# A change to a kernel

A Trainium2 kernel in raw Bass for eight cores. Each change is traced through the code before it is run; then its result is given, and at the end why.

## The inputs

From the reference program:

~~~python
kernel_name = 'mk_adaln_d2_jaxref_r8_e6a54d'
~~~

The reference program's inputs, by name, type and shape, before any split over the cores:

~~~text
L0_attn_x: float32 [8, 512, 128]
L0_attn_W_qkv: float32 [128, 384]
L0_attn_b_qkv: float32 [384]
L0_attn_W_out: float32 [128, 128]
L0_attn_b_out: float32 [128]
L0_ffn_gate_w: float32 [8, 128]
L0_ffn_rms_w: float32 [128]
L0_ffn_W1: float32 [8, 352, 128]
L0_ffn_W2: float32 [8, 352, 128]
L0_ffn_W3: float32 [8, 128, 352]
L0_c: float32 [8, 128]
L0_wmod: float32 [128, 768]
L1_attn_Wq: float32 [128, 128]
L1_attn_bq: float32 [128]
L1_attn_Wk: float32 [128, 128]
L1_attn_bk: float32 [128]
L1_attn_Wv: float32 [128, 1024]
L1_attn_bv: float32 [1024]
L1_attn_gamma: float32 [128]
L1_attn_beta: float32 [128]
L1_ffn_w_gate: float32 [352, 128]
L1_ffn_w_up: float32 [352, 128]
L1_ffn_w_down: float32 [128, 352]
L1_c: float32 [8, 128]
L1_wmod: float32 [128, 768]
~~~

## The kernel

This version passes the check below. Parts that the changes do not touch are left out, as marked.

~~~python
import math
from contextlib import ExitStack
import concourse.bass as bass
from concourse import mybir
F32 = mybir.dt.float32
F32R = mybir.dt.float32r
BF16 = mybir.dt.bfloat16
U32 = mybir.dt.uint32
ALU = mybir.AluOpType
ACT = mybir.ActivationFunctionType
AX = mybir.AxisListType
CORES = 8
P = 128
S, D = 512, 128
TB = S // P
E, DE = 8, 352
EH = E // 2
# ... lines 18 to 28 stand in the diff
        self.dk = D // heads
        self.rows = 2 + 3 * self.dk + (2 if causal else 0)
        self.block = 32 if self.rows <= 32 else 64
        self.per = P // self.block
        self.tiles = heads // self.per
        self.groups = heads // 4
# ... lines 35 to 48 stand in the diff
        k, c = self.units[u][-1]
        return c + S - self.first_query(k)
# ... lines 51 to 60 left out
        last = len(self.score_tiles) - 1
        for s in range(self.tiles):
            for n, tile in enumerate(self.score_tiles):
                order.append(("S", s, *tile))
# ... lines 65 to 85 left out
        heads = range(s * self.per, (s + 1) * self.per)
# ... lines 87 to 100 left out
        self.banks, self.count, self.ready, self.read, self.kinds = banks, len(read), ready, read, kinds
# ... lines 102 to 107 left out
        which = self.n % self.slots.count
        self.bank, self.read = self.slots.banks[:, which, :], self.slots.read[which]
# ... lines 110 to 113 left out
    def wait_ready(self, engine):
        engine.wait_ge(self.slots.ready, self.n + 1)
    def wait_read(self, engine):
        engine.wait_ge(self.read, self.n // self.slots.count + 1)
def columns(half):
    return slice(S // 2 * half, S // 2 * (half + 1))
def wait(engine, semaphore, value):
    if value > 0:
        engine.wait_ge(semaphore, value)
def wait_all(engine, waits):
    for semaphore, value in waits:
        engine.wait_ge(semaphore, value)
class Steps:
    def __init__(self, engine, semaphore):
        self.engine, self.semaphore, self.n = engine, semaphore, 0
# ... lines 129 to 134 left out
        self.nc, self.zeros, self.ready = nc, zeros, ready
    def keep(self, pe, bank, columns):
        pe.wait_ge(self.ready, 1)
        for first in range(0, columns, BANK):
            n = min(BANK, columns - first)
            self.nc.tensor.matmul(bank[:, 0:n], self.zeros[:, 0:P], self.zeros[:, 0:n], start=True, stop=True)
def spread(row, blocks=TB):
# ... lines 142 to 144 left out
        last = nc.vector.bn_stats(stats[:, t, :], source(t))
    steps.then(last)
    for t in blocks:
        last = nc.vector.bn_aggr(mv[:, t, :], stats[:, t, :])
# ... lines 149 to 151 left out
        last = nc.vector.tensor_scalar(out[:, t, :], source[:, t, :], mv[:, t, 0:1], rstd[:, t:t + 1],
                                       ALU.subtract, ALU.mult)
# ... lines 154 to 163 left out
    def wait(self, dve, asked):
        dve.wait_ge(self.rstd_ready, asked)
    def gpsimd(self, pool, out, variance):
        self.given += 1
        pool.wait_ge(self.var_ready, self.given)
        self.nc.gpsimd.tensor_tensor(out, variance, self.power[:, 0:variance.shape[-1]], ALU.pow)\
            .then_inc(self.rstd_ready, 1)
def modulated_norm(nc, dve, steps, rstds, out, source, stats, mv, rstd, mods, blocks):
# ... lines 172 to 174 left out
        last = nc.vector.scalar_tensor_tensor(out[:, t, :], source[:, t, :], mv[:, t, 0:1], mods[:, 1, :],
                                              ALU.subtract, ALU.mult)
    steps.then(last)
    rstds.wait(dve, asked)
    for t in blocks:
# ... lines 180 to 185 stand in the diff
class Quantizer:
    STEPS, SIZE = 8, 4
# ... lines 188 to 226 left out
class AttentionPhase:
    def __init__(self, nc, sb, sem, att, shared, w):
        self.nc, self.att, self.shared, self.w = nc, att, shared, w
# ... lines 230 to 233 left out
        self.vaug = sb(f"{name}_vaug", [P, TB, att.heads, SPARE])
# ... lines 235 to 241 stand in the diff
    def transposed(self, h, u):
        att = self.att
        s, i = divmod(h, att.per)
        return (s * len(att.units) + u) * att.per + i
    def transposed_bank(self, n):
        banks, last = self.shared["banks"], self.transposed(self.att.heads - self.att.per, 0)
        if n < last + T_BANKS:
# ... lines 249 to 268 stand in the diff
            slot = self.slot(kind, *k)
# ... lines 270 to 273 left out
                pe.wait_ge(sem["hn_ready"], k[0] + 1)
# ... lines 275 to 294 left out
                pe.wait_ge(sem["max_ready"], k[0] + 1)
# ... lines 296 to 307 left out
        if kind in ("QB", "KB"):
            part = columns(k[0])
            last = nc.tensor.matmul(bank[:, part], w["wqk"][:, int(kind == "KB"), :], hT[:, part],
# ... lines 311 to 340 stand in the diff
                                        sh["identr"][:, :], start=True, stop=True)
        if kind == "T":
            h, u = k
            n = self.transposed(h, u)
# ... lines 345 to 362 stand in the diff
            if kb == 0:
                self.slot("V", 0).wait_read(pe)
# ... lines 365 to 371 stand in the diff
                                        pt[:, g % 2, h, c:c + S - first], start=kb == 0, stop=kb == TB - 1)
            if kb == TB - 1:
# ... lines 374 to 385 left out
                        last = nc.tensor.matmul(out[:, r], ot[:, r:S:8], w["heads"][:, r, a, :, :],
                                                start=True, stop=True)
# ... lines 388 to 394 left out
        if kind in self.KINDS:
            slot.made(last)
    def scalar(self, act, kind, *k):
        nc, att, sh, w, sem = self.nc, self.att, self.shared, self.w, self.sem
# ... lines 399 to 406 left out
        if kind in ("QB", "KB"):
# ... lines 408 to 411 left out
            bias = w["bqk"][:, side:side + 1]
            part = columns(k[0])
            nc.scalar.activation(sh["parts"][:, side, 0, part], slot.bank[:, part], ACT.Identity, bias=bias)\
                .then_inc(sem["high_ready"], 1)
        if kind == "Q":
            slot = self.slot(kind, *k)
            slot.wait_ready(act)
            nc.scalar.activation(sh["qs"][:, k[0], :], slot.bank, ACT.Identity, bias=w["q_rows"][:, k[0]:k[0] + 1])\
                .then_inc(slot.read, 1)
# ... lines 421 to 428 stand in the diff
            n = self.transposed(h, u)
            g = h // 4
            act.wait_ge(sem["t_ready"], n + 1)
# ... lines 432 to 436 left out
                .then_inc(sem["p_ready"], 1)
# ... lines 438 to 450 left out
    def vector(self, dve, kind, *k):
        nc, att, sh, w, sem = self.nc, self.att, self.shared, self.w, self.sem
        qs, ks = sh["qs"], sh["ks"]
        dk = att.dk
        if kind in ("QB", "KB", "V", "S", "M", "OT", "P2") or kind == "K" and att.causal:
# ... lines 456 to 458 left out
        if kind in ("QB", "KB"):
            side = int(kind == "KB")
            dve.wait_ge(sem["high_ready"], len(HALVES) * (1 - side) + k[0] + 1)
            part = columns(k[0])
            nc.vector.scalar_tensor_tensor(sh["parts"][:, side, 1, part], bank[:, part], w["bqk"][:, side:side + 1],
# ... lines 464 to 471 stand in the diff
                last = nc.vector.tensor_tensor(
                    self.vaug[:, t, :, 0:dk], bank[:, t * D:(t + 1) * D].rearrange("p (h d) -> p h d", d=dk),
# ... lines 474 to 484 stand in the diff
                self.slot("S", s, *tile).wait_read(dve)
            parts = self.maxparts[:, s % 2, :, :].rearrange("p q (h r) -> p q h r", h=4)[:, :, 0:4:4 // att.per, :]
            if s == 0:
                wait_all(dve, w["maxparts_ready"])
            nc.vector.tensor_copy(parts[:, :, :, 0], self.max[:, s, :, :]).then_inc(sem["max_chain"], 1)
            dve.wait_ge(sem["max_chain"], s + 1)
            nc.vector.tensor_tensor(parts[:, :, :, 1], self.max[:, s, :, :], parts[:, :, :, 0].bitcast(F32),
                                    ALU.subtract).then_inc(sem["max_ready"], 1)
# ... lines 493 to 495 left out
        if kind == "OT":
# ... lines 497 to 511 left out
            nc.vector.tensor_tensor(dst.rearrange("p q (h d) -> p q h d", d=dk), o[:, :, :, 0:dk],
                                    r.unsqueeze(3).broadcast_to(list(r.shape) + [dk]), ALU.mult)\
                .then_inc(slot.read, 1)
        if kind == "P2":
            wait_all(dve, w["x_biased"])
# ... lines 517 to 534 stand in the diff
        banks = shared["banks"]
        self.up, self.gate, self.down, self.misc = banks[:, 0:3, :], banks[:, 3:6, :], banks[:, 6, :], banks[:, 7, :]
# ... lines 537 to 544 left out
        self.which = sb("moe_which", [P, TB, 8], U32)
        self.whichf = sb("moe_whichf", [P, TB, 2])
        self.gap, self.half = sb("moe_gap", [P, TB]), sb("moe_half", [P, TB])
# ... lines 548 to 552 left out
        self.sem = {n: sem(f"moe_{n}") for n in (
            "chain", "h_ready", "yn_ready", "yT_ready", "y_high_ready", "y_low_ready", "turned", "routed",
            "gap_ready", "half_ready", "gh_chain", "x_gh_ready", "ug_ready", "silu_ready", "hid_ready",
            "down_ready", "down_read")}
    def down_bank(self, e, t):
        return self.misc if e == E - 1 and t < TB // 2 else self.down
    def tensor(self, pe, fp4):
        nc, w, sem, ident = self.nc, self.w, self.sem, self.shared["ident"]
# ... lines 561 to 566 left out
        def expert(e):
            pe.wait_ge(w["low_ready"], e + 1)
            for c in range(3):
# ... lines 570 to 572 left out
                for out, k in ((self.up, 0), (self.gate, 1)):
                    for p, (weight, y) in enumerate(((w["high"], self.y_high), (w["low"], self.y_high),
# ... lines 575 to 577 left out
                        last = nc.tensor.matmul(out[0:CH[c], n % 3, :], weight[:, k, col:col + CH[c]], y[:, :],
                                                start=p == 0, stop=p == 2)
# ... lines 580 to 586 stand in the diff
            else:
                pe.wait_ge(fp4.read, 3)
# ... lines 589 to 614 left out
        nc, w, sem = self.nc, self.w, self.sem
# ... lines 616 to 637 left out
        nc, w, sem, X = self.nc, self.w, self.sem, self.shared["X"]
        mods = w["mods"]
# ... lines 640 to 645 left out
        for half in HALVES:
# ... lines 647 to 651 left out
        for half, n in zip(HALVES, asked):
# ... lines 653 to 715 left out
    def gpsimd(self, pool):
        nc, sem, X, mods = self.nc, self.sem, self.shared["X"], self.w["mods"]
        self.w["rstd"].gpsimd(pool, self.rstd[:, 0, :], self.mv[:, 0, :, 1])
        for half in HALVES:
            part = slice(half[0], half[-1] + 1)
            self.w["rstd"].gpsimd(pool, self.rstd[:, 1, part], self.mv[:, 1, part, 1])
        pool.wait_ge(sem["h_ready"], 1)
        nc.gpsimd.tensor_tensor(self.gh[:, :, :], self.h[:, :, :], spread(mods[:, 2, :]), ALU.mult)\
            .then_inc(sem["gh_chain"], 1)
        pool.wait_ge(sem["gh_chain"], 1)
        nc.gpsimd.tensor_tensor(X[:, :, :], X[:, :, :], self.gh[:, :, :], ALU.add).then_inc(sem["x_gh_ready"], 1)
class Fp4Weights:
    NAMES = ("wg", "wu", "wd")
    def __init__(self, nc, sb, sem, shared, w, bank):
        self.nc, self.shared, self.w, self.bank = nc, shared, w, bank
        self.quantize = Quantizer(nc, lambda n, *a: sb("w4_" + n, *a), sem("w4_quantized"), 3 * D)
        self.turned, self.read = sem("w4_turned"), sem("w4_read")
# ... lines 733 to 739 left out
        raw, ident = self.w[self.NAMES[n] + "_raw"], self.shared["ident"]
# ... lines 741 to 753 left out
        w, bank = self.w[self.NAMES[n]], self.bank
# ... lines 755 to 761 left out
class Fp4Phase:
    HB = 2
    def __init__(self, nc, sb, sem, shared, w, attention):
        self.nc, self.shared, self.w, self.attention = nc, shared, w, attention
        HB = self.HB
# ... lines 767 to 777 left out
        self.sem = {n: sem(f"f_{n}") for n in (
            "chain", "stored")}
    def slot(self, *task):
        return Slot(self.shared["slots"], "c", *task)
    def half(self, h):
        return range(self.HB * h, self.HB * (h + 1))
    def tensor(self, pe, kind, k, n=0):
        nc, w, sem, ident = self.nc, self.w, self.sem, self.shared["ident"]
        if kind not in ("XT", "GU", "GV", "TR", "DN"):
            return
        slot = self.slot(kind, k)
        bank = slot.bank
# ... lines 790 to 823 left out
    def scalar(self, act, kind, k, n=0):
        nc, sem = self.nc, self.sem
# ... lines 826 to 829 left out
        if kind not in ("XT", "GU", "TR"):
# ... lines 831 to 833 left out
        slot = self.slot(kind, k)
# ... lines 835 to 852 left out
        nc, w, X, blocks = self.nc, self.w, self.shared["X"], self.half(k)
        part = slice(blocks[0], blocks[-1] + 1)
        attn, mods = self.shared["attn"][:, part, :], w["mods"]
# ... lines 856 to 879 left out
    def vector(self, dve, kind, k, n=0):
        nc, w, sem, X = self.nc, self.w, self.sem, self.shared["X"]
# ... lines 882 to 912 left out
    def gpsimd(self, pool, kind, k, n=0):
        if kind == "F1" and n == 3:
            part = slice(self.HB * k, self.HB * (k + 1))
            self.w["rstd"].gpsimd(pool, self.rstd[:, part], self.mv[:, part, 1])
    def sync(self, sp, out):
        for k in range(TB // self.HB):
            self.slot("DN", k).wait_read(sp)
            part = slice(self.HB * k, self.HB * (k + 1))
            sp.dma_start(out.rearrange("(t p) d -> p t d", p=P)[:, part, :], self.shared["X"][:, part, :])\
                .then_inc(self.sem["stored"], 16)
        sp.wait_ge(self.sem["stored"], 16 * (TB // self.HB))
def adaln_two_layers(nc, i, out):
    L0, L1 = Attention("a", 16, True), Attention("c", 8, False)
    early = [("HT", 0), ("HT", 1), ("KB", 0), ("KB", 1), ("QB", 0), ("QB", 1), ("K", 0)]
# ... lines 927 to 934 stand in the diff
    norm = [[("F1", k, n) for n in range(Fp4Phase.NORM + Quantizer.STEPS)] for k in range(2)]
# ... lines 936 to 944 left out
    first = [hidden[t][n] for n in range(Quantizer.STEPS) for t in range(2)]
# ... lines 946 to 952 left out
    with ExitStack() as ctx:
        def sb(n, shape, dt=F32):
            return ctx.enter_context(nc.sbuf_tensor(n, shape, dt))
        def sem(n):
            return ctx.enter_context(nc.semaphore(n))
        banks = ctx.enter_context(nc.psum_tensor("banks", [P, 8, BANK], F32))[:, :, :]
        layers = [("a", a_tasks), ("c", c_tasks)]
        slots = [Slots(banks[:, 0:S_BANKS, :], sem("scores_ready"), [sem(f"scores{n}_read") for n in range(S_BANKS)],
                       ("KB", "S", "GU", "GV", "TR"), layers),
                 Slots(banks[:, 6:8, :], sem("misc_ready"), [sem(f"misc{n}_read") for n in range(2)],
                       ("MC", "MOD", "HT", "QB", "Q", "K", "V", "M", "OT", "P1", "P2", "XT", "DN"), layers)]
# ... lines 964 to 975 stand in the diff
        zeros_bf16 = sb("zeros_bf16", [P, BANK], BF16)
        clock = sh["clock"] = Clock(nc, zeros_bf16, sem("zeros_bf16_ready"))
        modcol = sb("modcol", [P, 2])
        mods = sb("mods", [P, 4, 3, D])
        modrows_dram = nc.dram_tensor("modrows_dram", (12 * D,), F32).ap()
        cT, csilu = sb("cT", [P, 2, 1]), sb("csilu", [P, 2, 1])
        loaded = {n: sem(f"{n}_loaded") for n in
                  ("x", "c", "wmod0", "wmod1", "first", "places", "second", "small", "w12_first",
# ... lines 984 to 990 stand in the diff
        preloaded = sb("preloaded", [P, 4])
        def layer_weights(n):
            return {"wqk": sb(f"{n}_wqk", [P, 2, D]), "bqk": sb(f"{n}_bqk", [P, 2]),
                    "places": sb(f"{n}_places", [P, 2, 2, P], F32R), "q_rows": sb(f"{n}_q_rows", [P, 4]),
# ... lines 995 to 998 left out
        c["heads"] = sb("c_heads", [P, 8, 2, 2, L1.dk + 1])
# ... lines 1000 to 1005 left out
        C = AttentionPhase(nc, sb, sem, L1, dict(sh), c)
        with ExitStack() as until_moe:
            def msb(n, shape, dt=F32):
                return until_moe.enter_context(nc.sbuf_tensor(n, shape, dt))
            m = {"raw": msb("w12_raw", [P, 2, EH * DE]), "high": msb("w12_high", [P, 2, E * DE], F32R),
                 "low": msb("w12_low", [P, 2, E * DE], F32R), "w3": msb("w3", [P, 3, E, D])}
            with ExitStack() as first:
                def fsb(n, shape, dt=F32):
                    return first.enter_context(nc.sbuf_tensor(n, shape, dt))
                a_pt = fsb("a_pt", [P, 2, 4, L0.columns])
                A = AttentionPhase(nc, fsb, sem, L0, dict(sh, pt=a_pt), a)
# ... lines 1017 to 1019 left out
                a["k_rows"] = fsb("a_k_rows", [P, S])[:, :]
            with ExitStack() as second:
                def ssb(n, shape, dt=F32):
                    return second.enter_context(nc.sbuf_tensor(n, shape, dt))
# ... lines 1024 to 1026 left out
                wv_wide, bv_wide = ssb("wv_wide", [P, 8 * D]), ssb("bv_wide", [P, 8 * D])
                c_places_raw = ssb("c_places_raw", [P, 2, 2, P])
                fp4_weights = Fp4Weights(nc, ssb, sem, sh, f, moe.misc)
        C.shared["pt"] = sb("c_pt", [P, 2, 4, L1.columns])
# ... lines 1031 to 1047 stand in the diff
        m.update(small, mods=mods[:, 1], small_loaded=loaded["small"], SMALL=SMALL, low_ready=ready["low"],
                 w3_scaled=ready["w3"])
# ... lines 1050 to 1052 left out
        row = lambda v: v.rearrange("(a n) -> a n", a=1).broadcast_to([P, v.shape[0]])
# ... lines 1054 to 1062 left out
        block = ctx.enter_context(nc.Block())
        @block.sync
        def _(sp):
            sp.dma_start(X[:, :, :], i["x"].rearrange("(t p) d -> p t d", p=P)).then_inc(loaded["x"], 16)
            for dst, src in ((sh["ident"][:, :], i["ident"]), (a["wqk"][:, :, :], i["a_wqk"]),
# ... lines 1068 to 1075 stand in the diff
                sp.dma_start(dst, src).then_inc(loaded["second"], 16)
            for n, src in enumerate(("W1T", "W2T")):
                sp.dma_start(m["raw"][:, n, :], i[src][:, 0:EH * DE]).then_inc(loaded["w12_first"], 16)
            for k in range(3):
                sp.dma_start(m["w3"][0:CH[k], k, :, :], i["W3T"][k * P:k * P + CH[k]]).then_inc(loaded["w3"], 16)
            for dst, src in ((small["router"][:, :], i["routerT"]), (small["rms"][:, :], column(i["rms_w"])),
                             (small["iota"][:, :], i["iota"])):
                sp.dma_start(dst, src).then_inc(loaded["small"], 16)
            for dst, src in ((c["wqk"][:, :, :], i["c_wqk"]), (c["bqk"][:, :], i["c_bqk"]),
# ... lines 1085 to 1091 stand in the diff
                        sp.dma_start(m["raw"][:, n, :], i[src][:, EH * DE:]).then_inc(loaded["w12_second"], 16)
            x_updated.wait_read(sp)
            sp.wait_ge(ready["raw_zeros"], 2)
            for n, src in (("wg_raw", i["w_gate"]), ("wu_raw", i["w_up"])):
                for k in range(3):
                    sp.dma_start(f[n][0:CH[k], k * D:(k + 1) * D], src[k * P:k * P + CH[k], :])\
                        .then_inc(loaded["raw"], 16)
            sp.dma_start(f["wd_raw"][:, :], i["w_down"]).then_inc(loaded["raw"], 16)
            for dst, src in ((wv_wide[:, :], i["Wv"]), (bv_wide[:, :], row(i["bv"])),
# ... lines 1101 to 1108 stand in the diff
            def zeros(n, phase):
                dk = phase.att.dk
                nc.gpsimd.memset(phase.maxparts[:, :, :, :].bitcast(F32), 0.0).then_inc(ready[f"{n}_zeros"], 1)
                nc.gpsimd.memset(phase.vaug[:, :, :, dk + 1:SPARE], 0.0).then_inc(ready[f"{n}_zeros"], 1)
                nc.gpsimd.memset(phase.vaug[:, :, :, dk], 1.0).then_inc(ready[f"{n}_zeros"], 1)
            def low(pool, e):
                cols, raw = slice(e * DE, (e + 1) * DE), slice(e % EH * DE, (e % EH + 1) * DE)
                pool.wait_ge(ready["high"], e + 1)
                nc.gpsimd.tensor_tensor(m["low"][:, :, cols], m["raw"][:, :, raw],
                                        m["high"][:, :, cols].bitcast(F32), ALU.subtract).then_inc(ready["low"], 1)
# ... lines 1119 to 1127 stand in the diff
                        Slot(slots, "a", "MOD", n).wait_read(pool)
                    rows = mods[0:1, :, :, :]
# ... lines 1130 to 1143 left out
                if kind == "WO":
                    pool.wait_ge(loaded["mods"], 16)
                    pool.wait_ge(loaded["second"], 16 * SECOND)
                    gate = mods[:, 0, 2, :]
# ... lines 1148 to 1150 left out
                    pool.wait_ge(A.sem["hn_ready"], len(HALVES))
                    nc.gpsimd.tensor_tensor(X[:, :, :], X[:, :, :], spread(a["bo"][:, :]), ALU.add)\
# ... lines 1153 to 1163 stand in the diff
                nc.gpsimd.memset(f[n][:, :], 0.0).then_inc(ready["raw_zeros"], 1)
            moe.gpsimd(pool)
# ... lines 1166 to 1172 stand in the diff
            nc.gpsimd.tensor_copy(c["places"][:, :, :, :], c_places_raw[:, :, :, :]).then_inc(ready["c_places"], 1)
            ones = sh["ident"][:, :].rearrange("p (t a c) -> p a t c", t=2, a=2)
            gate = mods[:, 2, 2, :].rearrange("p (r d) -> p r d", d=L1.dk)
# ... lines 1176 to 1180 left out
                nc.gpsimd.tensor_copy(c["heads"][:, :, :, t, L1.dk],
                                      ones[:, :, t, L1.dk].unsqueeze(1).broadcast_to([P, 8, 2]))\
# ... lines 1183 to 1195 left out
        def _(dve):
# ... lines 1197 to 1205 left out
            for kind, *k in a_tasks:
                if kind == "MC":
                    slot = Slot(slots, "a", kind, *k)
                    slot.wait_ready(dve)
                    nc.vector.tensor_copy(modcol[:, 0:1], slot.bank[:, 0:1])
# ... lines 1211 to 1217 stand in the diff
            def later(dve, e):
                if e == 6:
                    dve.wait_ge(loaded["c_second"], 16 * C_SECOND)
# ... lines 1221 to 1234 left out
                normalize(nc, hn, hn, C.mv, C.rstd, half).then_inc(C.sem["hn_ready"], 1)
# ... lines 1236 to 1274 left out
        def _(pe):
            for kind, *k in a_tasks:
                if kind in ("MC", "MOD"):
# ... lines 1278 to 1286 left out
                    else:
                        n, half = divmod(k[0], 2)
# ... lines 1289 to 1293 left out
                else:
                    if kind == "V":
                        pe.wait_ge(loaded["second"], 16 * SECOND)
                    A.tensor(pe, kind, *k)
            moe.tensor(pe, fp4_weights)
            for kind, *k in c_tasks:
                (fp4 if kind in FP4_KINDS else C).tensor(pe, kind, *k)
def kernel(**inputs):
    import ml_dtypes
    import numpy as np
# ... lines 1304 to 1310 stand in the diff
        for side, parts in enumerate(((0, 0, 1), (0, 1, 0))):
            for n, part in enumerate(parts):
                for head in range(att.per):
                    for j in range(att.dk):
                        out[:, head, j, side, part, head, 2 + n * att.dk + j] = 1.0
        return out.reshape(P, 2, 2, P)
    def query_rows(att):
        out = np.zeros((att.per, att.block, att.tiles), np.float32)
        if att.causal:
            for h in range(att.heads):
                slope = np.float32(2.0 ** (-0.5 * (h + 1)))
                mantissa, exponent = math.frexp(slope)
                high = math.ldexp(round(mantissa * 2 ** 12), exponent - 12)
                out[h % att.per, att.rows - 2:att.rows, h // att.per] = high, slope - high
        return out.reshape(P, att.tiles)
    def key_rows(att, tokens):
        out = np.zeros((att.per, att.block, tokens), np.float32)
# ... lines 1328 to 1334 stand in the diff
    later = np.triu(np.full((P, P), -1e30, np.float32), 1)
# ... lines 1336 to 1342 stand in the diff
        "W3T": lay(x["L0_ffn_W3"].transpose(2, 0, 1)), "wmod0": x["L0_wmod"], "wmod1": x["L1_wmod"],
        "c_wqk": pair(x["L1_attn_Wq"], x["L1_attn_Wk"]), "c_bqk": pair(x["L1_attn_bq"], x["L1_attn_bk"]),
# ... lines 1345 to 1353 stand in the diff
    nc = bacc.Bacc("TRN2", target_bir_lowering=False)
# ... lines 1355 to 1361 left out
~~~

## The check

Each version is built for the chip and then run in the instruction-level simulator with its race detector on. The run must end, and the outputs must be finite and agree with the reference within bounds. A version can fail by a data race, a semaphore race, a deadlock, NaN or inf, wrong values, a read of memory that it has not written, or a refusal by the build. The simulator fills memory that was never written with NaN and refuses most reads of bytes that still belong to an earlier tile.

## Change 1, to the kernel above

~~~diff
--- before.py
+++ after.py
@@ -18,11 +18,12 @@
 CH = [128, 128, 96]
 FP4 = 16
 SPARE = 32
+BANDS = 3
 HALVES = (range(0, TB // 2), range(TB // 2, TB))
 BANK = 512
 S_BANKS, T_BANKS = 3, 2
 RING = S_BANKS + T_BANKS
-HEAD_KEYS = 12
+SUMS = 2 * S_BANKS
 class Attention:
     def __init__(self, name, heads, causal):
         self.name, self.heads, self.causal = name, heads, causal
@@ -35,14 +36,16 @@
         self.scale = 1.0 / math.sqrt(self.dk)
         self.keep = {"MC": 13 * BANK, "HT": 38 * BANK, "M": 4 * BANK, "KB": 2 * BANK, "K": 2 * BANK, "Q": BANK,
                      "S": [0] * self.tiles if causal else [2 * BANK, 0, 0, 0]}
-        self.tile_heads = [min(self.per, BANK // self.keys(q)) for q in range(TB)]
-        self.score_tiles = [(q, i) for q in reversed(range(TB)) for i in range(0, self.per, self.tile_heads[q])]
+        self.score_rows = [[(3, 0)], [(2, 0)], [(1, 0), (0, 256)]] if causal else [[(q, 0)] for q in reversed(range(TB))]
+        self.score_tiles = [(n, i) for n in range(len(self.score_rows)) for i in range(self.per)]
         self.units = [[(0, 0)], [(1, 0)], [(2, 0), (3, 256)]] if causal else [[(k, 0)] for k in range(TB)]
         starts = [sum(self.width(v) for v in range(u)) for u in range(len(self.units))]
         self.starts, self.columns = starts, starts[-1] + self.width(len(self.units) - 1)
         self.place = {k: (u, starts[u] + c) for u, unit in enumerate(self.units) for k, c in unit}
     def keys(self, q):
         return P * (q + 1) if self.causal else S
+    def masked_score(self, s, i, q):
+        return s * TB * self.per + (self.per * (TB - 1 - q) + i if q > 1 else 2 * self.per + 2 * i + 1 - q)
     def first_query(self, k):
         return P * k if self.causal else 0
     def width(self, u):
@@ -180,6 +183,7 @@
         last = nc.vector.scalar_tensor_tensor(out[:, t, :], out[:, t, :], rstd[:, t:t + 1], mods[:, 0, :],
                                               ALU.mult, ALU.add)
     return last
+LOWEST = -3.0e38
 BELOW = 1.0 - 2.0 ** -22
 LEAD = 2.0 ** 22 - 2.0
 WHOLES = 2.0 ** 23 + 8.0
@@ -235,7 +239,7 @@
         self.maxparts = shared["maxparts"]
         self.max = sb(f"{name}_negmax", [P, att.tiles, TB, att.per])
         self.sem = {n: sem(f"{name}_{n}") for n in (
-            "keys0_placed", "keys1_placed", "hn_ready", "high_ready", "max_chain", "max_ready", "t_ready", "p_ready",
+            "masked", "hn_ready", "high_ready", "max_chain", "max_ready", "t_ready", "p_ready",
             "pv_ready", "ot_ready", "rec_ready")}
     def slot(self, *task):
         return Slot(self.shared["slots"], self.att.name, *task)
@@ -249,20 +253,13 @@
             return banks[:, S_BANKS + n % T_BANKS, :], n + 1 - T_BANKS
         j = (n - last) % RING
         return banks[:, S_BANKS + (last + j) % T_BANKS if j < T_BANKS else j - T_BANKS, :], n + 1 - RING
-    def wait_placed(self, engine, s):
-        engine.wait_ge(self.sem[f"keys{s % 2}_placed"], 16 * self.att.per * (s // 2 + 1))
-    def wait_staging(self, engine, s):
-        wait_all(engine, self.w["k_rows_ready"])
-        if s >= 2:
-            self.wait_placed(engine, s - 2)
-        if s == 2:
-            self.slot("S", 0, *self.att.score_tiles[-1]).wait_ready(engine)
-    def head_keys(self, h):
-        return self.shared["head_keys"][:, h % HEAD_KEYS, :]
+    def head_rows(self, h):
+        first = h % self.att.per * self.att.block
+        return slice(first, first + self.att.rows)
     KINDS = ("HT", "QB", "KB", "Q", "K", "V", "S", "M", "OT", "P1", "P2")
     def tensor(self, pe, kind, *k):
         nc, att, sh, w, sem = self.nc, self.att, self.shared, self.w, self.sem
-        ident, identb = sh["ident"], sh["identb"]
+        ident = sh["ident"]
         qs, hT, pt, pv = sh["qs"], sh["hT"], sh["pt"], sh["pv"]
         dk = att.dk
         if kind in self.KINDS:
@@ -311,30 +308,25 @@
                                     start=True, stop=True)
         if kind in ("Q", "K"):
             side, rows = int(kind == "K"), slice(32 * k[0], 32 * (k[0] + 1))
+            bands = att.causal and kind == "Q"
             for part in range(2):
                 last = nc.tensor.matmul(bank, w["places"][rows, side, part, :], sh["parts"][rows, side, part, :],
-                                        start=part == 0, stop=part == 1)
+                                        start=part == 0, stop=part == 1 and not bands)
+            if bands:
+                rows = slice(rows.start, rows.start + BANDS)
+                last = nc.tensor.matmul(bank, sh["bands"][rows, 0:P], sh["bands"][rows, P:P + S], start=False, stop=True)
         if kind == "V":
             for t in range(TB):
                 last = nc.tensor.matmul(bank[:, t * D:(t + 1) * D], hT[:, t * P:(t + 1) * P], w["wv"][:, :],
                                         start=True, stop=True)
         if kind == "S":
-            s, q, first = k
+            s, n, i = k
             self.slot("Q", s).wait_read(pe)
-            keys, alone = att.keys(q), s == 0 and att.tile_heads[q] == 1
-            if alone:
-                self.slot("K", 0).wait_read(pe)
-            else:
-                self.wait_placed(pe, s)
-            for j in range(att.tile_heads[q]):
-                i = first + j
-                rows = slice(i * att.block, i * att.block + att.rows) if alone else slice(0, P)
-                source = sh["ks"][:, 0, :] if alone else self.head_keys(s * att.per + i)
-                last = nc.tensor.matmul(bank[:, j * keys:(j + 1) * keys], qs[rows, s, q * P:(q + 1) * P],
-                                        source[rows, 0:keys], start=True, stop=not att.causal)
-                if att.causal:
-                    last = nc.tensor.matmul(bank[:, (j + 1) * keys - P:(j + 1) * keys], identb[:, :],
-                                            sh["mask"][:, 0, :], start=False, stop=True)
+            self.slot("K", s).wait_read(pe)
+            rows = self.head_rows(i)
+            for q, c in att.score_rows[n]:
+                last = nc.tensor.matmul(bank[:, c:c + att.keys(q)], qs[rows, s, q * P:(q + 1) * P],
+                                        sh["ks"][rows, s, 0:att.keys(q)], start=True, stop=True)
         if kind == "M":
             for q in range(TB):
                 last = nc.tensor.matmul(bank[:, q * P:(q + 1) * P], self.maxparts[:, k[0] % 2, q, :],
@@ -345,18 +337,19 @@
             s = h // att.per
             if h % att.per == 0 and u == 0:
                 self.slot("M", s).wait_read(pe)
-                if s == 0:
-                    self.wait_placed(pe, 0)
             bank, before = self.transposed_bank(n)
             wait(pe, sem["p_ready"], before)
+            rows = self.head_rows(h)
             for kb, c in att.units[u]:
                 first = att.first_query(kb)
-                last = nc.tensor.matmul(bank[:, c:c + S - first],
-                                        self.head_keys(h)[:, kb * P:(kb + 1) * P], qs[:, s, first:S],
-                                        start=True, stop=not att.causal)
                 if att.causal:
-                    last = nc.tensor.matmul(bank[:, c:c + P], identb[:, :], sh["mask"][:, 1, :],
-                                            start=False, stop=True)
+                    banded = slice(rows.start, rows.stop + BANDS)
+                    last = nc.tensor.matmul(bank[:, c:c + P], sh["ks"][banded, s, kb * P:(kb + 1) * P],
+                                            qs[banded, s, first:first + P], start=True, stop=True)
+                    first, c = first + P, c + P
+                if first < S:
+                    last = nc.tensor.matmul(bank[:, c:c + S - first], sh["ks"][rows, s, kb * P:(kb + 1) * P],
+                                            qs[rows, s, first:S], start=True, stop=True)
             last.then_inc(sem["t_ready"], 1)
         if kind == "PV":
             g, kb = k
@@ -365,7 +358,10 @@
                 wait_all(pe, w["vaug_ready"])
                 wait(pe, sem["ot_ready"], g)
             u, c = att.place[kb]
-            pe.wait_ge(sem["p_ready"], self.transposed(4 * g + 3, u) + 1)
+            if att.causal:
+                pe.wait_ge(sem["masked"], TB * g + kb + 1)
+            else:
+                pe.wait_ge(sem["p_ready"], self.transposed(4 * g + 3, u) + 1)
             first = att.first_query(kb)
             for h in range(4):
                 last = nc.tensor.matmul(pv[SPARE * h:SPARE * (h + 1), first:S], self.vaug[:, kb, 4 * g + h, :],
@@ -421,8 +417,8 @@
         if kind == "K" and not att.causal:
             slot = self.slot(kind, *k)
             slot.wait_ready(act)
-            self.wait_staging(act, k[0])
-            nc.scalar.activation(sh["ks"][:, k[0] % 2, :], slot.bank, ACT.Identity, bias=w["k_rows"])\
+            wait_all(act, w["k_rows_ready"])
+            nc.scalar.activation(sh["ks"][:, k[0], :], slot.bank, ACT.Identity, bias=w["k_rows"])\
                 .then_inc(slot.read, 1)
         if kind == "T":
             h, u = k
@@ -464,8 +460,8 @@
                                            sh["parts"][:, side, 0, part].bitcast(F32), ALU.add, ALU.subtract)\
                 .then_inc(slot.read, 1)
         if kind == "K" and att.causal:
-            self.wait_staging(dve, k[0])
-            nc.vector.tensor_tensor(ks[:, k[0] % 2, :], bank, w["k_rows"], ALU.add).then_inc(slot.read, 1)
+            wait_all(dve, w["k_rows_ready"])
+            nc.vector.tensor_tensor(ks[:, k[0], :], bank, w["k_rows"], ALU.add).then_inc(slot.read, 1)
         if kind == "V":
             wait_all(dve, w["bv_ready"])
             for t in range(TB):
@@ -474,11 +470,18 @@
                     w["bv"][:, :].rearrange("p (h d) -> p h d", d=dk), ALU.add)
             last.then_inc(slot.read, 1)
         if kind == "S":
-            s, q, first = k
-            heads, keys = att.tile_heads[q], att.keys(q)
-            nc.vector.tensor_reduce(self.max[:, s, q, first:first + heads],
-                                    bank[:, 0:heads * keys].rearrange("p (h k) -> p h k", h=heads),
-                                    AX.X, ALU.max, negate=True).then_inc(slot.read, 1)
+            s, n, i = k
+            for q, c in att.score_rows[n]:
+                keys, top = att.keys(q), self.max[:, s, q, i:i + 1]
+                sums = sh["sums"][:, att.masked_score(s, i, q) % SUMS, 0:keys]
+                if att.causal:
+                    if (s, n, i) == (0, 0, 0):
+                        wait_all(dve, w["mask_ready"])
+                    last = nc.vector.tensor_tensor_reduce(sums, bank[:, c:c + keys],
+                                                          sh["mask"][:, S - keys:S], 1.0, LOWEST, ALU.add, ALU.max, top)
+                else:
+                    last = nc.vector.tensor_reduce(top, bank[:, c:c + keys], AX.X, ALU.max)
+            last.then_inc(slot.read, 1)
         if kind == "MP":
             s = k[0]
             for tile in att.score_tiles:
@@ -517,18 +520,16 @@
             part = slice(att.blocks(*k)[0], att.blocks(*k)[-1] + 1)
             nc.vector.tensor_tensor(sh["X"][:, part, :], sh["X"][:, part, :],
                                     bank.rearrange("p (t d) -> p t d", t=TB)[:, part], ALU.add).then_inc(slot.read, 1)
-    def sync(self, sp, kind, *k):
-        if kind == "K":
-            att, sh, s = self.att, self.shared, k[0]
-            self.slot("K", s).wait_read(sp)
-            if s == 0:
-                wait_all(sp, self.w["keys_zero"])
-            wait(sp, self.sem["t_ready"], len(att.units) * ((s + 1) * att.per - HEAD_KEYS))
-            for i in range(att.per):
-                rows = slice(i * att.block, (i + 1) * att.block)
-                sp.dma_start(self.head_keys(s * att.per + i)[rows, :].bitcast(F32),
-                             sh["ks"][rows, s % 2, :].bitcast(F32))\
-                    .then_inc(self.sem[f"keys{s % 2}_placed"], 16)
+    def gpsimd(self, pool, kind, *k):
+        if kind == "T" and self.att.causal and k[0] % 4 == 3:
+            att, (h, u) = self.att, k
+            g = h // 4
+            pool.wait_ge(self.sem["p_ready"], self.transposed(h, u) + 1)
+            for kb, c in att.units[u]:
+                start = att.starts[u] + c
+                p = self.shared["pt"][:, g % 2, :, start:start + P]
+                self.nc.gpsimd.affine_select(p, p, [[0, 4], [1, P]], ALU.is_ge, 0.0, base=0, channel_multiplier=-1)\
+                    .then_inc(self.sem["masked"], 1)
 class MoePhase:
     def __init__(self, nc, sb, sem, shared, w):
         self.nc, self.shared, self.w = nc, shared, w
@@ -580,7 +581,7 @@
                 last.then_inc(sem["ug_ready"], 1)
         def finish(e):
             if e == 0:
-                pe.wait_ge(w["w3_scaled"], 3)
+                pe.wait_ge(w["w3_scaled"], 6)
             pe.wait_ge(sem["hid_ready"], 3 * (e + 1))
             if e < E - 1:
                 wait(pe, sem["down_read"], e)
@@ -927,8 +928,9 @@
     between = {
         (0, 1): [("Q", 1), ("HIGH", 0), ("LOW", 0)], (0, 2): [("K", 1)],
         (0, 3): [("MOD", 1), ("HIGH", 1), ("LOW", 1)], (0, 5): [("MOD", 2), ("HIGH", 2), ("LOW", 2)],
-        (0, 7): [("MOD", 3), ("HIGH", 3), ("LOW", 3)], (0, 9): [("V", 0)], (0, 10): [("GATES", 0)], (1, 1): [("WO", 0)],
-        (2, 10): [("W3", 0), ("W3", 1), ("W3", 2)]}
+        (0, 7): [("MOD", 3), ("HIGH", 3), ("LOW", 3)], (0, 9): [("V", 0)], (0, 10): [("GATES", 0)], (2, 1): [("WO", 0)],
+        (2, 4): [("W3", 0, 0)], (2, 7): [("W3", 0, 1)], (2, 10): [("W3", 1, 0)],
+        (3, 1): [("W3", 1, 1)], (3, 4): [("W3", 2, 0)], (3, 7): [("W3", 2, 1)]}
     a_tasks = L0.tasks([("MC", 0)] + early + [("Q", 0), ("MOD", 0)], between)
     a_tasks += [("P1", 0), ("P1", 1), ("P2", 0), ("P2", 1)]
     c_tasks = L1.tasks(early + [("Q", 0)], {(0, 1): [("K", 1), ("Q", 1)], (0, 4): [("V", 0)]})
@@ -964,12 +966,11 @@
         X = sb("X", [P, TB, D])
         sh = {
             "slots": slots, "banks": banks, "pv": banks[:, 5, :], "X": X,
-            "ident": sb("ident", [P, P]), "identb": sb("identb", [P, P], BF16), "identr": sb("identr", [P, P], F32R),
-            "mask": sb("mask", [P, 2, P], BF16),
+            "ident": sb("ident", [P, P]), "identr": sb("identr", [P, P], F32R),
+            "mask": sb("mask", [P, S]), "bands": sb("bands", [P, P + S], BF16), "sums": sb("sums", [P, SUMS, S], BF16),
             "hn": sb("hn", [P, TB, D]), "hT": sb("hT", [P, S]),
             "parts": sb("parts", [P, 2, 2, S], F32R), "maxparts": sb("maxparts", [P, 2, TB, P], F32R),
-            "qs": sb("qs", [P, 4, S], F32R), "ks": sb("ks", [P, 2, S], F32R),
-            "head_keys": sb("head_keys", [P, HEAD_KEYS, S], F32R),
+            "qs": sb("qs", [P, 4, S], F32R), "ks": sb("ks", [P, 4, S], F32R),
             "ot": sb("ot", [P, S]), "rec": sb("rec", [P, 16]), "attn": sb("attn", [P, TB, D]),
         }
         power = sb("power", [P, TB])
@@ -984,7 +985,7 @@
                    "w12_second", "w3", "raw", "c_first", "c_second", "mods")}
         ready = {n: sem(f"{n}_ready") for n in
                  ("silu", "a_places", "c_places", "a_scaled", "c_scaled", "modrows", "wo", "x_biased", "fold",
-                  "a_zeros", "c_zeros", "a_keys_zero", "c_keys_zero", "c_heads", "raw_zeros", "high",
+                  "a_zeros", "c_zeros", "mask_zeros", "c_heads", "raw_zeros", "high",
                   "low", "w3", "wd")}
         ln_chain, mod_chain, modrows_stored = sem("ln_chain"), sem("mod_chain"), sem("modrows_stored")
         out_chain = sem("out_chain")
@@ -1031,17 +1032,16 @@
         fp4 = Fp4Phase(nc, sb, sem, sh, f, C)
         FIRST, PLACES, SECOND, SMALL, RAW, C_FIRST, C_SECOND = 3, 5, 4, 3, 7, 4, 5
         a.update(ident_ready=[(loaded["first"], 16 * FIRST)], qk_ready=[(ready["a_scaled"], 2)],
-                 places_ready=[(ready["a_places"], 1)],
+                 places_ready=[(ready["a_places"], 1), (loaded["places"], 16 * PLACES)],
                  k_rows_ready=[(loaded["places"], 16 * PLACES)],
                  v_ready=[(loaded["second"], 16 * SECOND)], bv_ready=[(loaded["second"], 16 * SECOND)],
-                 keys_zero=[(ready["a_keys_zero"], 1)],
+                 mask_ready=[(loaded["places"], 16 * PLACES), (ready["mask_zeros"], 1)],
                  vaug_ready=[(ready["a_zeros"], 3)], maxparts_ready=[(ready["a_zeros"], 3)],
                  out_ready=[(ready["wo"], 1)], x_biased=[(ready["x_biased"], 1)],
                  affine=(modcol[:, 1:2], modcol[:, 0:1]), affine_ready=[])
         c.update(ident_ready=[], qk_ready=[(ready["c_scaled"], 2)], places_ready=[(ready["c_places"], 1)],
                  k_rows_ready=[(loaded["c_first"], 16 * C_FIRST)],
                  v_ready=[(ready["fold"], 2)], bv_ready=[(ready["fold"], 2)],
-                 keys_zero=[(ready["c_keys_zero"], 1)],
                  heads_ready=[(ready["c_heads"], 4)],
                  vaug_ready=[(ready["c_zeros"], 3)], maxparts_ready=[(ready["c_zeros"], 3)],
                  affine=(c["gamma"][:, 0:1], c["beta"][:, 0:1]), affine_ready=[(loaded["c_second"], 16 * C_SECOND)])
@@ -1068,8 +1068,8 @@
                              (a["bqk"][:, :], i["a_bqk"])):
                 sp.dma_start(dst, src).then_inc(loaded["first"], 16)
             for dst, src in ((places_raw, i["a_places"]), (a["q_rows"][:, :], i["a_q_rows"]),
-                             (a["k_rows"], i["a_k_rows"]), (sh["identb"][:, :], i["identb"]),
-                             (sh["mask"][:, :, :], i["mask"])):
+                             (a["k_rows"], i["a_k_rows"]), (sh["bands"][:, :], i["a_bands"]),
+                             (sh["mask"][:, S - P:S], i["mask"])):
                 sp.dma_start(dst, src).then_inc(loaded["places"], 16)
             for dst, src in ((a["wv"][:, :], i["a_wv"]), (a["bv"][:, :], row(i["a_bv"])),
                              (a["wo"][:, :], i["W_out"]), (a["bo"][:, :], row(i["b_out"]))):
@@ -1085,7 +1085,6 @@
                              (c["q_rows"][:, :], i["c_q_rows"]), (c_ones[:, :], i["c_ones"])):
                 sp.dma_start(dst, src).then_inc(loaded["c_first"], 16)
             for kind, *k in a_tasks:
-                A.sync(sp, kind, *k)
                 if kind == "LOW" and k[0] == EH - 1:
                     sp.wait_ge(ready["low"], EH)
                     for n, src in enumerate(("W1T", "W2T")):
@@ -1101,8 +1100,6 @@
                              (c_places_raw[:, :, :, :], i["c_places"]), (c["beta"][:, :], column(i["beta"])),
                              (c["gamma"][:, :], column(i["gamma"]))):
                 sp.dma_start(dst, src).then_inc(loaded["c_second"], 16)
-            for kind, *k in c_tasks:
-                C.sync(sp, kind, *k)
             fp4.sync(sp, out)
         @block.gpsimd
         def _(pool):
@@ -1119,9 +1116,9 @@
             nc.gpsimd.memset(zeros_bf16[:, :], 0.0).then_inc(clock.ready, 1)
             nc.gpsimd.memset(power[:, :], -0.5).then_inc(power_ready, 1)
             pool.wait_ge(power_ready, 1)
+            nc.gpsimd.memset(sh["mask"][:, 0:S - P], 0.0).then_inc(ready["mask_zeros"], 1)
             zeros("a", A)
             rstd.gpsimd(pool, A.rstd[:, :], A.mv[:, :, 1])
-            nc.gpsimd.memset(sh["head_keys"][:, :, :].bitcast(F32), 0.0).then_inc(ready["a_keys_zero"], 1)
             for kind, *k in a_tasks:
                 if kind == "GATES":
                     for n in range(4):
@@ -1153,11 +1150,13 @@
                         .then_inc(ready["x_biased"], 1)
                 elif kind == "LOW":
                     low(pool, *k)
+                elif kind == "T":
+                    A.gpsimd(pool, kind, *k)
                 elif kind == "W3":
                     pool.wait_ge(loaded["w3"], 48)
-                    k = k[0]
-                    w3 = m["w3"][0:CH[k], k, :, :]
-                    gate = mods[0:CH[k], 1, 2, :].unsqueeze(1).broadcast_to([CH[k], E, D])
+                    k, half = k
+                    w3 = m["w3"][0:CH[k], k, half * EH:(half + 1) * EH, :]
+                    gate = mods[0:CH[k], 1, 2, :].unsqueeze(1).broadcast_to([CH[k], EH, D])
                     nc.gpsimd.tensor_tensor(w3, w3, gate, ALU.mult).then_inc(ready["w3"], 1)
             x_updated.wait_read(pool)
             for n in ("wg_raw", "wu_raw"):
@@ -1166,7 +1165,6 @@
             for e in range(EH, E):
                 low(pool, e)
             zeros("c", C)
-            nc.gpsimd.memset(sh["head_keys"][:, 0:L1.heads, :].bitcast(F32), 0.0).then_inc(ready["c_keys_zero"], 1)
             pool.wait_ge(loaded["c_first"], 16 * C_FIRST)
             scale_queries(nc.gpsimd, c, L1, "c")
             pool.wait_ge(loaded["c_second"], 16 * C_SECOND)
@@ -1211,7 +1209,7 @@
                     nc.vector.tensor_scalar(modcol[:, 1:2], slot.bank[:, 1:2], 1.0, None, ALU.add)\
                         .then_inc(slot.read, 1)
                     dve.wait_ge(loaded["places"], 16 * PLACES)
-                    nc.vector.tensor_copy(sh["identr"][:, :], sh["ident"][:, :])
+                    nc.vector.tensor_scalar(sh["identr"][:, :], sh["ident"][:, :], -1.0, None, ALU.mult)
                     nc.vector.tensor_copy(a["places"][:, :, :, :], places_raw).then_inc(ready["a_places"], 1)
                 else:
                     A.vector(dve, kind, *k)
@@ -1304,7 +1302,6 @@
     import concourse.bacc as bacc
     from concourse.bass_utils import run_bass_kernel_spmd
     x = {k: np.asarray(v) for k, v in inputs.items()}
-    bf16 = ml_dtypes.bfloat16
     lay = np.ascontiguousarray
     def places(att):
         out = np.zeros((att.tiles, att.per, att.dk, 2, 2, att.per, att.block), np.float32)
@@ -1328,7 +1325,16 @@
         out[:, 0:2] = 1.0
         if att.causal:
             out[:, att.rows - 2:att.rows] = np.arange(tokens)
+            for j in range(BANDS):
+                out[:, att.rows + j] = np.arange(tokens) % P // 32 == j + 1
         return out.reshape(P, tokens)
+    def bands(att):
+        out = np.zeros((att.tiles, P // att.tiles, P + S), np.float32)
+        for j in range(BANDS):
+            for i in range(att.per):
+                out[:, j, i * att.block + att.rows + j] = 1.0
+            out[:, j, P:] = np.where(np.arange(S) % P // 32 <= j, -1e30, 0.0)
+        return out.reshape(P, P + S).astype(ml_dtypes.bfloat16)
     def pair(queries, keys):
         return lay(np.stack([queries, keys], -2 if queries.ndim == 2 else -1))
     L0, L1 = Attention("a", 16, True), Attention("c", 8, False)
@@ -1336,7 +1342,7 @@
     W, b = x["L0_attn_W_qkv"], x["L0_attn_b_qkv"]
     arrays = {
         "a_wqk": pair(W[:, 0:D], W[:, D:2 * D]), "a_bqk": pair(b[0:D], b[D:2 * D]),
-        "a_places": places(L0), "a_q_rows": query_rows(L0), "a_k_rows": key_rows(L0, S),
+        "a_places": places(L0), "a_q_rows": query_rows(L0), "a_k_rows": key_rows(L0, S), "a_bands": bands(L0),
         "a_wv": lay(W[:, 2 * D:]), "a_bv": lay(b[2 * D:]), "W_out": x["L0_attn_W_out"], "b_out": x["L0_attn_b_out"],
         "routerT": lay(x["L0_ffn_gate_w"].T), "rms_w": x["L0_ffn_rms_w"],
         "W1T": lay(x["L0_ffn_W1"].reshape(E * DE, D).T), "W2T": lay(x["L0_ffn_W2"].reshape(E * DE, D).T),
@@ -1345,9 +1351,9 @@
         "c_places": places(L1), "c_q_rows": query_rows(L1), "c_ones": key_rows(L1, 1),
         "Wv": x["L1_attn_Wv"], "bv": x["L1_attn_bv"], "gamma": x["L1_attn_gamma"], "beta": x["L1_attn_beta"],
         "w_gate": x["L1_ffn_w_gate"], "w_up": x["L1_ffn_w_up"], "w_down": x["L1_ffn_w_down"],
-        "ident": np.eye(P, dtype=np.float32), "identb": np.eye(P, dtype=bf16),
+        "ident": np.eye(P, dtype=np.float32),
         "iota": lay(np.broadcast_to(np.arange(E, dtype=np.float32), (P, E))),
-        "mask": lay(np.stack([later, later.T], 1).astype(bf16)),
+        "mask": later,
     }
     cores = [dict(arrays, x=lay(x["L0_attn_x"][n]), c0T=lay(x["L0_c"][n:n + 1].T), c1T=lay(x["L1_c"][n:n + 1].T))
              for n in range(CORES)]
~~~

### Trace

1. The diff, in order.
 - Constants: `BANDS=3`, `SUMS=6`, `LOWEST`; `HEAD_KEYS` goes.
 - `score_rows`, `score_tiles`, `masked_score`: one head per S task, and q=1 and q=0 share a bank.
 - `keysN_placed` goes and `masked` comes; `head_rows` replaces `head_keys`.
 - PE: Q gets a bf16 band matmul; S and T read `ks[rows, s]`; PV waits on `masked`.
 - K evictions (ACT, DVE) write `ks[:, s]`.
 - DVE S: `tensor_tensor_reduce` into `sums` and `max`, with no negation.
 - `sync` goes; `gpsimd` does `affine_select` on `pt`.
 - W3 becomes six halves, and WO moves to (2,1).
 - Buffers: `mask` [P,512] F32, `bands` bf16, `sums` bf16, `ks` with four tiles; `identb` and `head_keys` go.
 - Readiness lists, loads, memsets, negated `identr`, host arrays.

2. Shapes. Layer a has dk 8, rows 2+24+2=28, block 32, per 4, tiles 4. Bands occupy rows 28 to 30 of each block, so `slice(rows.start, rows.stop + BANDS)` ends at 31, inside 32. Layer c has rows 50, block 64, per 2. Score tiles number 3*4=12 for a (11 before) and 8 for c. Keys (0,10), (2,10) and (3,7) all exist. Space: `head_keys` frees 24576 bytes and `identb` 256. `ks` adds 4096, `sums` 6144, `bands` 1280, `mask` about 1536. The sum shrinks.

3. Does `sums` get overwritten by an unordered DVE write? `masked_score` gives i for q=3, 4+i for q=2, 8+2i for q=1, 9+2i for q=0, and 16 more per s. Score m reuses slot m-6. Tile 6 (m=6) reuses tile 0. Tile 8 (m=8,9) reuses tiles 2 and 3. Tile 11 (14,15) reuses tile 8 (8,9). Tile 12 (s=1, m=16) reuses m=10, tile 9. The S ring has three banks, so a ready tile t implies that tile t-3 was read, provided that the left-out PE wait on the slot is in place. In each case the earlier tile is at most t-3, and `last.then_inc(slot.read, 1)` sits on the later of two FIFO instructions. The spacing of six is exactly enough.

4. Mask for the maximum. `sh["mask"][:, S - keys:S]` ends in the 128 columns of `later`, with zeros before. Bank columns c:c+keys end in the diagonal block, with queries on partitions, so key > query gets -1e30. For q=0 the range is 384:512, and bank 256:384 was written by the q=0 matmul. Columns 0:384 come from the Pool memset (`mask_zeros`) and 384:512 from the fifth `places` DMA; `mask_ready` names both and is waited at (0,0,0), the first S. One input is PSUM and one SBUF, so the single-PSUM-input rule in the Trainium skill's PSUM page holds. `top` is fp32; only the discarded elementwise output is bf16. A maximum shared by all keys need not be exact anyway. The argument order and any precision check on this call are not visible.

5. Sign. Both branches now store +max, in layer c too. The high and low parts are made from it. M multiplies by `identr`, now -1 times ident, so the bank holds -max as before. The writer is DVE in MC, after the `first` load that the old copy needed, and `max_ready` follows later on DVE. Signs agree.

6. Bands on Q. For tile k, rows 32k to 32k+2 carry a 1 at column 32i+28+j, and -1e30 where query%128//32 <= j. The group runs start, middle with `stop=False`, then bands with `start=False, stop=True`. All three sit in the same 32-row group of the array, so no two row tiles meet in one bank. `places` fills at most row 25 and slopes take 26 and 27, so rows 28 to 30 receive only the bands. K has zeros there plus the indicator from `k_rows`. The product puts -1e30 on key block b against query blocks < b. `places_ready` now includes 16*5 of `loaded["places"]`, and the loads count places_raw, q_rows, k_rows, bands and mask: five. The PE line that waits on that list is left out; the list existed for these same tasks.

7. Can exp overflow in the unmasked 32x32 corner? The key exceeds the query by at most 31 and the largest slope is 0.707, giving about 22 plus a score difference; e^22 is finite, far below the fp32 limit near e^88. `affine_select` then fills where query - key < 0: pattern `[1, P]` with `channel_multiplier=-1`, keys on partitions. It keeps the diagonal and replaces the rest with 0.

8. T matmuls. Unit 2: kb=2 writes 0:128 banded, then 128:256; kb=3 writes 256:384 banded, then first=512, which skips the second. All are single `start=True, stop=True` writes to disjoint columns, so clearing bits loses no data. One head means one row group per bank; the bank of n-2 or n-5 is waited through `p_ready`. S tile n=2 likewise uses one head's rows. No collision appears.

9. `masked`. Pool acts on T with h=4g+3 and waits for `transposed(h,u)+1` = (3g+u)*4+4, covering four heads. It increments once per kb: 1, 1, 2, so kb of group g is number 4g+kb+1. PE waits for exactly `TB * g + kb + 1`: g=0,kb=0 is 1; g=1,kb=2 is 7; g=3,kb=3 is 16. Starts are 0, 512, 896, and 896+256=1152, matching `att.place`. The unselected columns are ordered through Pool's `p_ready` wait. ACT's reuse of `pt[g%2]` for g+2 is behind PV, which waited for every select of g. Pool may touch SBUF.

10. Does Pool block itself? LOW 0 to 3 and GATES sit in s=0. T waits need ACT and PE at the same task, and PV follows T in the list. WO at (2,1) precedes W3 at (2,4), so its `loaded["mods"]` wait still covers the gate read. W3 increments six times in disjoint halves of EH=4, and `finish` waits for 6. WO and `x_biased` still precede P1 and P2. No cycle shows.

11. Removed waits. `wait_placed` guarded the copied keys; S now has `self.slot("K", s).wait_read(pe)`, and T follows S for the same s. `ks` has four tiles, so no reuse inside a layer. Layer c writes `ks` after `slot.wait_ready(act)`, whose PE matmul follows all of layer a's reads, and the TensorE page states that matmuls complete in program order. The `t_ready` pacing on SP protected only `head_keys`, now gone. SP's remaining `low` wait needs EH increments and gets them.

12. Forecast. The riskiest new access is Pool's in-place select on `pt` between ACT and PE; `pe.wait_ge(sem["masked"], TB * g + kb + 1)` closes it. The tight `sums` reuse closes at distance three tiles. What remains open is the builder's view of the new DVE call with a bf16 output, and left-out waits. A pass is the expected result.

Verdict before the run: it passes the check (chance of passing: 80 in 100).

### Result

The version passed the check. It also gave the right result on a Trainium2 chip.

## Why change 1 passed

A near version failed with a data race:

~~~text
RaceCondition: Single-core race (core 0)
WRITE(junk) without proper synchronization with prior op WRITE(junk) which is DVE instruction #25, but this WRITE is only synchronized with DVE instructions through #24.
Prior Instruction I-268 : DVE TENSOR_TENSOR_REDUCE_ADD_MAX wait:S[mask_zeros_ready]>=1 out=[dt.bfloat16@junk_set:[[512, 128], [1, 512]], dt.float32@a_negmax_set+12:[[64, 128], [1, 1]]] in=[dt.float32@banks_set+1024:[[4096, 128], [1, 512]], dt.float32@mask_set:[[512, 128], [1, 512]], -300000000000000000000000000000000000000, 1] isa_opcode=174 verify=True op_name=TENSOR_TENSOR_REDUCE_ADD_MAX rd1_en=True subdim=0 shape=CustomDveShape.TTSS imm2=0.0 row=1 perf_max=0 stateful=False 
[cut]
~~~

From that version to this one (the hunks that bear on the fault; 10 others are left out):

~~~diff
--- before.py
+++ after.py
@@ -19,8 +19,10 @@
 FP4 = 16
 SPARE = 32
+BANDS = 3
 HALVES = (range(0, TB // 2), range(TB // 2, TB))
 BANK = 512
 S_BANKS, T_BANKS = 3, 2
 RING = S_BANKS + T_BANKS
+SUMS = 2 * S_BANKS
 class Attention:
     def __init__(self, name, heads, causal):
@@ -43,4 +45,6 @@
     def keys(self, q):
         return P * (q + 1) if self.causal else S
+    def masked_score(self, s, i, q):
+        return s * TB * self.per + (self.per * (TB - 1 - q) + i if q > 1 else 2 * self.per + 2 * i + 1 - q)
     def first_query(self, k):
         return P * k if self.causal else 0
@@ -460,8 +474,9 @@
             for q, c in att.score_rows[n]:
                 keys, top = att.keys(q), self.max[:, s, q, i:i + 1]
+                sums = sh["sums"][:, att.masked_score(s, i, q) % SUMS, 0:keys]
                 if att.causal:
                     if (s, n, i) == (0, 0, 0):
                         wait_all(dve, w["mask_ready"])
-                    last = nc.vector.tensor_tensor_reduce(sh["junk"][:, 0:keys], bank[:, c:c + keys],
+                    last = nc.vector.tensor_tensor_reduce(sums, bank[:, c:c + keys],
                                                           sh["mask"][:, S - keys:S], 1.0, LOWEST, ALU.add, ALU.max, top)
                 else:
@@ -952,5 +968,5 @@
             "slots": slots, "banks": banks, "pv": banks[:, 5, :], "X": X,
             "ident": sb("ident", [P, P]), "identr": sb("identr", [P, P], F32R),
-            "mask": sb("mask", [P, S]), "junk": sb("junk", [P, S], BF16),
+            "mask": sb("mask", [P, S]), "bands": sb("bands", [P, P + S], BF16), "sums": sb("sums", [P, SUMS, S], BF16),
             "hn": sb("hn", [P, TB, D]), "hT": sb("hT", [P, S]),
             "parts": sb("parts", [P, 2, 2, S], F32R), "maxparts": sb("maxparts", [P, 2, TB, P], F32R),
~~~

The easiest place to break is the elementwise output of `tensor_tensor_reduce`, a result that no instruction reads. In the near version every causal score wrote `sh["junk"][:, 0:keys]`, one buffer. Its message names two writes of `junk` with no synchronization between them: the prior one is the first score (512 columns, waiting on `mask_zeros_ready`), and the later one, whose own line is cut off, is synchronized only through DVE #24 while the prior is #25. Being on one queue did not count as an order for the detector.

This version writes `sh["sums"][:, att.masked_score(s, i, q) % SUMS, 0:keys]`. Scores are numbered 0 to 15 per `s` in issue order, so a slot returns after six scores. The score tiles use three banks, and a tile has at most two scores, so the earlier writer of a slot always lies at least three tiles back: scores 8 and 9 (tile 8) follow scores 2 and 3 (tiles 2 and 3), and 14 and 15 (tile 11) follow 8 and 9. That tile's `last.then_inc(slot.read, 1)` is what PE needs before it refills the bank, and DVE waits for PE's refill. This chain passes through slot waits that are left out, so its exact form is likely rather than printed. The rule about same-queue writes comes from the message.

The trace in hindsight. The forecast was right. Step 3 decided it: the reuse of `sums` is at least three tiles back, and that recounts correctly. Step 2's "Score tiles number 3*4=12 for a (11 before)" also recounts. The old tile heads were 1, 1, 2 and 4, which gives 4+4+2+1 = 11, so that count stands. In step 3, "In each case the earlier tile is at most t-3" is true, and "The spacing of six is exactly enough" is true as well, though the step did not show that five would be too few; with five slots score 9 (tile 8) would meet score 4 (tile 4), and score 15 (tile 11) score 10 (tile 9), only two back, so six stands. Steps 3 and 6 rested on left-out slot or list waits, and steps 10 and 11 on the left-out order of the task list. The result settles the builder's view of the bf16 output.

To carry over. When a DVE instruction gains an output that nothing reads, treat that output as a real write: count how many instructions lie between two writes of the same slot and find the semaphore chain that orders them.
